# A change to a kernel

A Trainium2 kernel in Tile. Each change is traced through the code before it is run; then its result is given, and at the end why.

## The inputs

From the reference program:

~~~python
kernel_name = 'mk_adj_resnorm_d2_adj_64_78966a'
def setup_inputs(seed: int = 0):
    np.random.seed(seed)
    _w = jnp.asarray
    def _rec_inputs():
        import jax
        import jax.numpy as jnp
        _gk = jax.random.key(seed)
        x = -0.0005207 + 1.001 * jax.random.normal(jax.random.fold_in(_gk, 1), (16, 1024, 64), jnp.float32)
        _a = jax.random.bernoulli(jax.random.fold_in(_gk, 2), 0.00390625, (16, 1024, 1024))
        _a = jnp.logical_or(_a, jnp.swapaxes(_a, -1, -2))
        _a = jnp.logical_or(_a, jnp.eye(1024, dtype=bool))
        adj = _a.astype(jnp.int32)
        return x, adj
    x, adj = _rec_inputs()
    def _L0_gnn_setup():
        import jax, jax.numpy as jnp
        import numpy as np
        B, M, D, H, NBT = (256, 128, 64, 8, 5)
        NEG_SLOPE = 0.2
        key = jax.random.key(seed)
        ks = jax.random.split(key, 10)
        s = 1.0 / np.sqrt(D)
        sp = 1.0 / np.sqrt(D * H)
        return {'atom_embeddings': jax.random.normal(ks[0], (B, M, D), dtype=jnp.float32), 'edges': jax.random.randint(ks[1], (B, M, M), 0, NBT, dtype=jnp.int32), 'Wq': jax.random.normal(ks[2], (D, D * H), dtype=jnp.float32) * s, 'bq': jnp.zeros((D * H,), dtype=jnp.float32), 'Wk': jax.random.normal(ks[3], (D, D * H), dtype=jnp.float32) * s, 'bk': jnp.zeros((D * H,), dtype=jnp.float32), 'Wv': jax.random.normal(ks[4], (D, D * H), dtype=jnp.float32) * s, 'bv': jnp.zeros((D * H,), dtype=jnp.float32), 'edge_bias': jax.random.normal(ks[5], (NBT, H), dtype=jnp.float32) * 0.1, 'Wp': jax.random.normal(ks[6], (D * H, D), dtype=jnp.float32) * sp, 'bp': jnp.zeros((D,), dtype=jnp.float32)}
    _L0_gnn_all = _L0_gnn_setup()
    _L0_gnn_in = {k: v for k, v in _L0_gnn_all.items() if k in ('Wq', 'bq', 'Wk', 'bk', 'Wv', 'bv', 'edge_bias', 'Wp', 'bp', )}
    del _L0_gnn_all
    def _L1_gnn_setup():
        import jax, jax.numpy as jnp
        import numpy as np
        ALPHA = 0.2
        NEG_INF = -9000000000000000.0
        key = jax.random.key(seed)
        ks = jax.random.split(key, 6)
        B, N, F_IN, F_OUT = (4, 1024, 64, 64)
        h = jax.random.normal(ks[0], (B, N, F_IN), dtype=jnp.float32)
        adj = jax.random.randint(ks[1], (B, N, N), 0, 2, dtype=jnp.int32)
        lin_w = jax.random.normal(ks[2], (F_OUT, F_IN), dtype=jnp.float32) * (1.0 / np.sqrt(F_IN))
        lin_b = jax.random.normal(ks[3], (F_OUT,), dtype=jnp.float32) * 0.02
        W_w = jax.random.normal(ks[4], (F_OUT, 2 * F_OUT), dtype=jnp.float32) * (1.0 / np.sqrt(2 * F_OUT))
        a = jax.random.normal(ks[5], (F_OUT, 1), dtype=jnp.float32) * (1.414 / np.sqrt(F_OUT))
        return {'h': h, 'adj': adj, 'lin_w': lin_w, 'lin_b': lin_b, 'W_w': W_w, 'a': a}
    _L1_gnn_all = _L1_gnn_setup()
    _L1_gnn_in = {k: v for k, v in _L1_gnn_all.items() if k in ('lin_w', 'lin_b', 'W_w', 'a', )}
    del _L1_gnn_all
    return {
        "x": x,
        "adj": adj,
        "L0_gnn_Wq": _L0_gnn_in["Wq"],
        "L0_gnn_bq": _L0_gnn_in["bq"],
        "L0_gnn_Wk": _L0_gnn_in["Wk"],
        "L0_gnn_bk": _L0_gnn_in["bk"],
        "L0_gnn_Wv": _L0_gnn_in["Wv"],
        "L0_gnn_bv": _L0_gnn_in["bv"],
        "L0_gnn_edge_bias": _L0_gnn_in["edge_bias"],
        "L0_gnn_Wp": _L0_gnn_in["Wp"],
        "L0_gnn_bp": _L0_gnn_in["bp"],
        "L1_gnn_lin_w": _L1_gnn_in["lin_w"],
        "L1_gnn_lin_b": _L1_gnn_in["lin_b"],
        "L1_gnn_W_w": _L1_gnn_in["W_w"],
        "L1_gnn_a": _L1_gnn_in["a"],
    }
~~~

## The kernel

This version passes the check below. Parts that the changes do not touch are left out, as marked.

~~~python
from contextlib import ExitStack
import concourse.bass as bass
import concourse.tile as tile
from concourse import mybir
from concourse.bass import ds, ts
from concourse.masks import make_identity
from concourse._compat import with_exitstack
F32 = mybir.dt.float32
I32 = mybir.dt.int32
AF = mybir.ActivationFunctionType
ALU = mybir.AluOpType
NEG = -(2.0**100)
SLOPE = 0.2
EPS = 1e-5
GR = 8
SEG = 256
WIN = 34
# ... lines 18 to 27 left out
):
    nc = tc.nc
    B, N, D = x.shape
    H = edge_bias.shape[1]
    HD = H * D
    P = 128
    NT = N // P
# ... lines 35 to 38 left out
    cst = ctx.enter_context(tc.tile_pool(name="cst", bufs=1))
    dram = ctx.enter_context(tc.tile_pool(name="dram", bufs=2, space=bass.MemoryType.DRAM))
    fast = ExitStack()
    fst = fast.enter_context(tc.tile_pool(name="fst", bufs=1))
# ... lines 43 to 45 left out
    ident = cst.tile([P, P], F32, name="ident")
# ... lines 47 to 51 left out
    def sub(n):
        return slice(n * D, n * D + D)
# ... lines 54 to 59 left out
    def halves(name, cols_):
        t = fst.tile([P] + cols_, F32, tag=name, name=name)
        nc.gpsimd.memset(t, 0.0)
        return t
# ... lines 64 to 66 left out
    def head_T(w, name):
        t = tmp.tile([P, NC, D], F32, tag=name, name=name)
        for c in range(NC):
            pw = bank(f"{name}_{c}")
            nc.tensor.transpose(pw[:, 0, 0:D], w[:, ts(c, P)], ident[0:D, 0:D])
            nc.vector.tensor_copy(t[:, c, :], pw[:, 0, 0:D])
        return t
    wqT, wkT, wvT = (head_T(w, n) for w, n in ((wq_l, "wqT"), (wk_l, "wkT"), (wv_l, "wvT")))
    def columns(b, name):
        t = tmp.tile([P, NC], F32, tag=name, name=name)
        nc.sync.dma_start(t, b.rearrange("(c p) -> p c", p=P))
        return t
# ... lines 79 to 85 stand in the diff
    for h in range(H):
        c, r = h // 2, sub(h % 2)
        pw = bank(f"h_{h}")
        pc = bank(f"hc_{h}")
        for n in range(2):
            o = sub(n)
            nc.tensor.matmul(pw[o, 0, 0:D], wqT[r, c, :], wkT[r, c, :], start=True, stop=True)
            nc.tensor.matmul(pw[o, 1, 0:D], wvT[r, c, :], wp_l[r, c, :], start=True, stop=True)
# ... lines 94 to 100 stand in the diff
        nc.vector.tensor_scalar(qb[:, h : h + 1], pw[:, 2, 0:1], QS1, None, ALU.mult)
        nc.tensor.matmul(pc[0:1, 0, 0:1], bq_c[r, c : c + 1], bk_c[r, c : c + 1], start=True, stop=True)
        nc.vector.tensor_scalar(wc1[:, h : h + 1], pc[0:1, 0, 0:1], QS1, None, ALU.mult)
    eb1 = tmp.tile([1, H], F32, name="eb1")
    nc.sync.dma_start(eb1, edge_bias[1:2, :])
    nc.vector.tensor_tensor(wc1, wc1, eb1, ALU.add)
    wc_row = tmp.tile([1, 2, H, GR], F32, name="wc_row")
    for n in range(2):
        nc.vector.tensor_copy(wc_row[:, n, :, :], wc1.unsqueeze(2).to_broadcast([1, H, GR]))
    wcb = fst.tile([P, 1], F32, name="wcb")
    pw = bank("wcb")
    nc.tensor.matmul(
        pw[:, 0, 0:1], wc_row.rearrange("o n h i -> o (n h i)"), ones[0:1, 0:1], start=True, stop=True
# ... lines 114 to 119 stand in the diff
        nc.sync.dma_start(bp_c[sub(n), :], bp.unsqueeze(1))
        for c in range(NC):
# ... lines 122 to 128 stand in the diff
    nc.sync.dma_start(lb_c, lin_b.unsqueeze(1))
    pw = bank("ww")
    for n in range(2):
        nc.tensor.transpose(pw[0:D, n, 0:D], ww_l[:, ts(n, D)], ident[0:D, 0:D])
    wwT = tmp.tile([D, 2, D], F32, name="wwT")
    nc.vector.tensor_copy(wwT, pw[0:D, 0:2, 0:D])
    lin2 = halves("lin2", [2, D])
    w1h = halves("w1h", [2, D])
    w2d = fst.tile([P, D], F32, name="w2d")
    pw = bank("lin")
# ... lines 139 to 147 left out
    pw = bank("ub")
    nc.tensor.matmul(pw[0:1, 0, 0:D], lb_c, w12b, start=True, stop=True)
    ub_r = tmp.tile([1, 2, D], F32, name="ub_r")
    nc.vector.tensor_copy(ub_r[:, 0, :], pw[0:1, 0, 0:D])
    nc.sync.dma_start(ub_r[:, 1, :], lin_b.unsqueeze(0))
    rows_b = fst.tile([P, 2, D], F32, name="rows_b")
    pw = bank("rows_b")
# ... lines 155 to 168 stand in the diff
    one_i = tmp.tile([P, 1], I32, name="one_i")
    nc.vector.memset(one_i, 1)
    code_i = tmp.tile([P, 1], I32, name="code_i")
    nc.vector.tensor_scalar(ri, ri, GR - 1, None, ALU.bitwise_and)
    nc.vector.tensor_tensor(code_i, one_i, ri, ALU.logical_shift_left)
    nc.vector.tensor_scalar(code_i, code_i, LAST - 1, None, ALU.bitwise_and)
    code = fst.tile([P, 1], F32, name="code")
# ... lines 176 to 189 left out
    in_q = fst.tile([P, NQ], F32, name="in_q")
# ... lines 191 to 194 left out
    rep_q = fst.tile([P, NQ, H, GR], BF16, name="rep_q")
# ... lines 196 to 199 left out
    ident_b = fst.tile([P, P], BF16, name="ident_b")
# ... lines 201 to 207 left out
    bad = cst.tile([P, 1], F32, name="bad")
    nc.vector.memset(bad, 0.0)
    setup.close()
    CORNERS = ((0, 0), (1, 1), (0, 1), (1, 0))
    NG = N // GR
    NSEG = N // SEG
    SLOTS = P
    SHARE = 2 * WIN - CAP2
    FIRST = WIN - SHARE
    KEY = 2 * SEG
    KEPT = 40
    MULT = 4
    XX = mybir.AxisListType.X
    per = fast.enter_context(tc.tile_pool(name="g_per", bufs=1))
# ... lines 222 to 228 stand in the diff
        return ap[n * 512 : n * 512 + 512, :].rearrange("(t r) d -> r t d", r=D)
    def columns_T(ps, src):
        for t in range(NT):
            for n in range(2):
                nc.tensor.matmul(ps[sub(n), ts(t, D)], src[:, t, :], ident[:, sub(n)], start=True, stop=True)
    def rows_T(ps, src, w):
        for t in range(src.shape[1] // D):
# ... lines 236 to 242 stand in the diff
            nc.sync.dma_start(xs[sub(n), :, :], by_rows(x[b], n))
            nc.sync.dma_start(
                dg[sub(n), :], diag[n * 512 : n * 512 + 512].rearrange("(t r) -> r t", r=D)
            )
        flags = per.tile([P, 32], F32, tag="flags", name=f"flags_{b}")
# ... lines 248 to 252 left out
            ab = per.tile([P, NT, 2, SEG], BF16, tag="ab", name=f"ab_{b}_{hs}")
            for T in range(NT):
                ad = dbl.tile([P, 2, SEG], I32, tag="ad", bufs=3, name=f"ad_{b}_{hs}_{T}")
# ... lines 256 to 278 left out
        def ints(n, name):
            return per.tile([P, NSEG, n], I32, tag=name, name=f"{name}_{b}")
# ... lines 281 to 287 left out
        for j in range(MULT):
            less = ints(8, f"left{j + 1}")
# ... lines 290 to 298 left out
        src, dst = kb, ka
        for r in range(1, KEPT // 8):
# ... lines 301 to 304 left out
            src, dst = dst, src
# ... lines 306 to 310 left out
        nc.vector.tensor_copy(wv_[:, :, 0, :], lv[:, :, 0, 0:WIN])
        nc.vector.tensor_copy(wv_[:, :, 1, 0:SHARE], lv[:, :, 1, FIRST:WIN])
        nc.vector.tensor_copy(wv_[:, :, 1, SHARE:WIN], lv[:, :, 1, 0:FIRST])
        who = ints(WIN, "who")
        nc.vector.tensor_scalar(who, win, SHIFT, None, ALU.logical_shift_right)
# ... lines 316 to 322 stand in the diff
        hv = who.rearrange("p (s a) k -> p s a k", a=2)
        slot = per.tile([P, 2, CAP2], BF16, tag="slot", name=f"slot_{b}")
        nc.vector.tensor_copy(slot[:, :, 0:FIRST], hv[:, :, 0, 0:FIRST])
        nc.vector.tensor_tensor(slot[:, :, FIRST:WIN], hv[:, :, 0, FIRST:WIN], hv[:, :, 1, 0:SHARE], ALU.max)
        nc.vector.tensor_copy(slot[:, :, WIN:CAP2], hv[:, :, 1, SHARE:WIN])
        both = sml.tile([P, 2, SHARE], F32, tag="both", bufs=2, name=f"both_{b}")
# ... lines 329 to 333 left out
        rows_s = per.tile([P, NT, 2 * CAP2], BF16, tag="rows_s", name=f"rows_s_{b}")
        for n in range(2):
            for q in range(NQ):
                r = slice(D * n + GR * q, D * n + GR * q + GR)
                nc.sync.dma_start(
                    rows_s[r],
# ... lines 340 to 346 stand in the diff
        own = sml.tile([P, NT, GR], F32, tag="own", bufs=2, name=f"own_{b}")
        nc.vector.tensor_tensor(
            own, dgf.unsqueeze(2).to_broadcast([P, NT, GR]), own_i.unsqueeze(1).to_broadcast([P, NT, GR]), ALU.mult
        )
        nc.vector.tensor_scalar(mask[:, :, 2 * CAP2 : SLOTS], own, 0.0, NEG, ALU.is_equal, ALU.mult)
        nc.vector.tensor_scalar(dgf, dg, 2.0, None, ALU.is_ge)
        nc.vector.tensor_reduce(flags[:, 18:19], dgf, XX, ALU.max)
        fl = sml.tile([P, 1], F32, tag="fl", bufs=2, name=f"fl_{b}")
        nc.vector.tensor_reduce(fl, flags, XX, ALU.max)
        nc.vector.tensor_scalar(fl, fl, 0.5, None, ALU.is_ge)
# ... lines 357 to 368 stand in the diff
    def gather(b, t, layer, t3, own_T, col_d):
        nm = f"{b}_{layer}_{t}"
        cb = dbl.tile([P, NSEG, 2, NQ, WIN], BF16, tag="cb", bufs=3, name=f"cb_{nm}")
        nc.sync.dma_start(
            cb.rearrange("p s n q k -> p (s n q k)"),
            col_d[t].rearrange("s n q k -> (s n q k)").unsqueeze(0).to_broadcast([P, NSEG * 2 * NQ * WIN]),
        )
        f = []
        for j in range(2):
            fj = dbl.tile([P, NSEG, 2, NQ, WIN], BF16, tag="f", bufs=4, name=f"f_{nm}_{j}")
            nc.vector.tensor_scalar(
                fj.rearrange("p s n q k -> p (s n q k)"), cb.rearrange("p s n q k -> p (s n q k)"),
# ... lines 381 to 387 stand in the diff
        for hs in range(2):
            pg = ps_g.tile([P, NQ, CAP2], F32, tag="g", name=f"pg_{nm}_{hs}")
            for a_ in range(2):
                for j in range(2):
                    for k in range(3):
                        cuts = (0, SHARE, WIN) if a_ and j + k == 0 else (0, WIN)
                        for at, to in zip(cuts, cuts[1:]):
                            for n in range(2):
                                nc.tensor.matmul(
                                    pg[sub(n), :, FIRST * a_ + at : FIRST * a_ + to],
                                    t3[:, k, 4 * hs + 2 * a_ + j, :], f[j][:, 2 * hs + a_, n, :, at:to],
                                    start=(a_ + j + k == 0), stop=(a_ + j + k == 4),
                                )
            dst = xg[:, :, hs * CAP2 : hs * CAP2 + CAP2]
            if hs and layer:
                nc.vector.tensor_copy(dst, pg)
            else:
# ... lines 405 to 411 stand in the diff
                nc.tensor.transpose(pt[:, q, :], xg[:, 4 * m + q, :], ident)
            nc.scalar.copy(xn[:, ts(m, 4), :], pt)
        return xn
    def norm(dst, y, nm):
        mv = sml.tile([P, NT, 2], F32, tag="mv", bufs=2, name=f"mv_{nm}")
        for j in range(NT):
            s6 = sml.tile([P, 6], F32, tag="st", name=f"st_{nm}_{j}")
            nc.vector.bn_stats(s6, y[:, j, :])
            nc.vector.bn_aggr(mv[:, j, :], s6)
        sd = sml.tile([P, NT], F32, tag="sd", name=f"sd_{nm}")
        nc.scalar.activation(sd, mv[:, :, 1], AF.Sqrt, bias=eps)
        rs = sml.tile([P, NT], F32, tag="rs", name=f"rs_{nm}")
# ... lines 424 to 487 stand in the diff
                        ls[:, q, :], ls[:, q, :], AF.Exp, bias=neg[:, q : q + 1], accum_out=den[:, q : q + 1]
# ... lines 489 to 660 stand in the diff
    nc.vector.tensor_copy(any_bad, pbad[0:1, 0:1])
    fast.close()
    def all_pairs(dcst, one, two, wide, rows, small, ps_s, ps_t, ps_o):
        w_aug = []
        for n, (w, b) in enumerate(((wq, bq), (wk, bk), (wv, bv))):
# ... lines 666 to 681 left out
        pt = ps_t.tile([P, 4, P], F32, tag="t", name="pt_w")
# ... lines 683 to 694 left out
        a_win = dcst.tile([P, 62], F32, name="a_win")
# ... lines 696 to 712 left out
        step = dcst.tile([P, H], F32, name="step")
# ... lines 714 to 726 left out
            t = one.tile([D + 1, N], F32, tag="xT", name=name)
# ... lines 728 to 738 left out
        def normalise(dst, y, mv, name):
            sd = small.tile([P, NT], F32, tag="sd", name=f"sd_{name}")
            nc.scalar.activation(sd, mv[:, :, 1], AF.Sqrt, bias=eps)
            rs = small.tile([P, NT], F32, tag="rs", name=f"rs_{name}")
# ... lines 743 to 747 left out
        def transpose_into(dst, src, name):
            for c in range(NT // 4):
                pt = ps_t.tile([P, 4, P], F32, tag="t", name=f"pt_{name}_{c}")
# ... lines 751 to 756 left out
        def layer0(b, xs):
            xT = with_ones(xs, "xT0")
# ... lines 759 to 776 left out
            def kinds(T):
                oh = wide.tile([P, 4, N], F32, tag="wide", name=f"oh_{T}")
                for q in range(4):
                    ad = rows.tile([P, N], I32, tag="adj", bufs=3, name=f"ad_{T}_{q}")
                    src = adj[ds(b, 1), T * P + 32 * q : T * P + 32 * q + 32, :].rearrange("o p n -> (o p) n")
# ... lines 782 to 789 left out
            def scores(T, c):
                ss = [ps_s.tile([P, N], F32, tag="s", name=f"s_{T}_{c}_{r}") for r in range(2)]
# ... lines 792 to 806 left out
                ls, ms = [], []
                for r in range(2):
# ... lines 809 to 814 left out
                    mx = small.tile([P, 1], F32, tag="mx", name=f"mx_{T}_{c}_{r}")
                    nc.vector.tensor_tensor_reduce(
                        out=lr, in0=ss[r], in1=up, op0=ALU.add, op1=ALU.max, scale=1.0, scalar=-3.0e38,
                        accum_out=mx,
                    )
                    nm = small.tile([P, 1], F32, tag="nm", name=f"nm_{T}_{c}_{r}")
# ... lines 821 to 824 left out
            def weights(T, c, ls, ms):
                for r in range(2):
                    sm = small.tile([P, 1], F32, tag="sm", name=f"sm_{T}_{c}_{r}")
                    nc.scalar.activation(ls[r], ls[r], AF.Exp, bias=ms[r], accum_out=sm)
                    rs = small.tile([P, 1], F32, tag="ri", name=f"ri_{T}_{c}_{r}")
                    nc.vector.reciprocal(rs, sm)
                    nc.vector.tensor_scalar(ls[r], ls[r], rs, None, ALU.mult)
            def attend(T, c, ls):
                g, it = divmod(T, GI)
                if it == 0:
                    pT[c] = two.tile([P, 2, NT, GI * P], F32, tag="pT", name=f"pT_{g}_{c}")
                for r in range(2):
                    transpose_into(pT[c][:, r, :, ts(it, P)], ls[r], f"{T}_{c}_{r}")
                if it < GI - 1:
                    return
                if c == 0:
                    oT[g] = two.tile([P, NC, GI * P], F32, tag="oT", name=f"oT_{g}")
                po = ps_o.tile([P, 512], F32, tag="o", name=f"po_{g}_{c}")
                for j in range(NT):
                    for r in range(2):
                        h = 2 * c + r
                        nc.tensor.matmul(
                            po[r * D : r * D + D, : GI * P], v[:, j, h * D : h * D + D], pT[c][:, r, j, :],
                            start=(j == 0), stop=(j == NT - 1),
                        )
                nc.vector.tensor_copy(oT[g][:, c, :], po[:, : GI * P])
                if c < NC - 1:
                    return
                for i in range(GI):
                    t = g * GI + i
                    pj = ps_o.tile([P, 512], F32, tag="o", name=f"pj_{t}")
                    for cc in range(NC):
                        nc.tensor.matmul(
                            pj[:, :D], oT[g][:, cc, ts(i, P)], wp_sb[:, cc, :], start=(cc == 0), stop=False
                        )
                    nc.tensor.matmul(pj[:, :D], ones[0:1, :], bp_sb, start=False, stop=True)
                    nc.vector.tensor_tensor(y[:, t, :], pj[:, :D], xs[:, t, :], ALU.add)
                    moments(mv, y, t, f"0_{t}")
            late = None
            for g in range(NT // GI):
                for c in range(NC):
                    for it in range(GI):
                        T = g * GI + it
                        ls, ms = scores(T, c)
# ... lines 869 to 916 left out
                mx = small.tile([P, 1], F32, tag="mx", name=f"mx1_{T}")
# ... lines 918 to 921 left out
                ng = small.tile([P, 1], F32, tag="nm", name=f"nm1_{T}")
# ... lines 923 to 928 left out
            def attend(T, lr, rs):
                pT = two.tile([P, NT, P], F32, tag="pT", name=f"pT1_{T}")
                transpose_into(pT, lr, f"1_{T}")
                po = ps_o.tile([P, 512], F32, tag="o", name=f"po1_{T}")
                for j in range(NT):
                    nc.tensor.matmul(
                        po[:, :D], pT[:, j, :], hp[:, j, :], start=(j == 0), stop=(j == NT - 1)
                    )
                nc.vector.tensor_scalar(o[:, T, :], po[:, :D], rs, None, ALU.mult)
# ... lines 938 to 986 left out
    with ExitStack() as st:
        pools = [
            st.enter_context(tc.tile_pool(name=n, bufs=k))
            for n, k in (("dcst", 1), ("one", 1), ("two", 2), ("wide", 3), ("rows", 4), ("small", 6))
        ]
        pools += [
            st.enter_context(tc.tile_pool(name=n, bufs=2, space=bass.MemoryType.PSUM))
# ... lines 994 to 1002 left out
_OUTS = [((16, 1024, 64), "float32")]
def kernel(**inputs):
# ... lines 1005 to 1011 left out
    for name in _INS:
        a = _np.ascontiguousarray(inputs[name])
        arrays[f"in_{name}_dram"] = a
        args.append(nc.dram_tensor(f"in_{name}_dram", a.shape, _mybir.dt.from_np(a.dtype), kind="ExternalInput").ap())
    for i, (shape, dtype) in enumerate(_OUTS):
        dt = _mybir.dt.from_np(_np.dtype(dtype))
        args.append(nc.dram_tensor(f"out_{i}_dram", shape, dt, kind="ExternalOutput").ap())
# ... lines 1019 to 1021 left out
    got = tuple(r.results[0][f"out_{i}_dram"] for i in range(len(_OUTS)))
    return got[0]
~~~

## The check

Each version is built for the chip and then run in the instruction-level simulator with its race detector on. The run must end, and the outputs must be finite and agree with the reference within bounds. A version can fail by a data race, a semaphore race, a deadlock, NaN or inf, wrong values, a read of memory that it has not written, or a refusal by the build. The simulator fills memory that was never written with NaN and refuses most reads of bytes that still belong to an earlier tile. Tile gives a tile its slot at its first write; tiles of one tag take their slots in the order in which the code first writes them, while other ready work may be reordered; a deadlock over slots is found when the kernel is built. The race detector takes semaphore waits and drains, with what follows from them, as order. Queue order serves between TensorE's matmuls and transposes, except in the row-tile case below; on another engine it does not order a compute instruction's write after an earlier compute instruction's read, whatever the distance. It also counts as data races, when nothing orders them, two engines on one PSUM bank and 32-partition quadrant, reads included; two matmuls from different row tiles of one tiling mode into one bank and quadrant; and two Pool instructions in which different Q7 cores both read or both write the same 16 partitions, the cores being counted from each operand's start partition. A wait on an engine's compute instruction covers its earlier compute instructions. Most reads of SBUF or PSUM bytes last written under another tensor's name are refused, padding included.

## Change 1, to the kernel above

~~~diff
--- before.py
+++ after.py
@@ -79,7 +79,7 @@
     bq_c, bk_c, bv_c = (columns(b, n) for b, n in ((bq, "bq_c"), (bk, "bk_c"), (bv, "bv_c")))
     QS1 = 1.0 / float(D) ** 0.5
     aqk = halves("aqk", [2, H, D])
-    wvp = halves("wvp", [H, 2, D])
+    wvp = fst.tile([P, H, D], F32, name="wvp")
     qb = fst.tile([P, H], F32, name="qb")
     wc16 = halves("wc16", [2, GR, 2, H, GR])
     wc1 = tmp.tile([1, H], F32, name="wc1")
@@ -94,7 +94,7 @@
             nc.tensor.matmul(pw[o, 2, 0:1], wkT[r, c, :], bq_c[r, c : c + 1], start=True, stop=True)
             nc.tensor.matmul(pw[o, 3, 0:1], wqT[r, c, :], bk_c[r, c : c + 1], start=True, stop=True)
             nc.vector.tensor_scalar(aqk[o, n, h, :], pw[o, 0, 0:D], QS1, None, ALU.mult)
-            nc.vector.tensor_copy(wvp[o, h, n, :], pw[o, 1, 0:D])
+            nc.vector.tensor_copy(wvp[o, h, :], pw[o, 1, 0:D])
             for c_ in range(2):
                 for i in range(GR):
                     nc.vector.tensor_scalar(wc16[o, c_, i, c_, h, i : i + 1], pw[o, 3, 0:1], QS1, None, ALU.mult)
@@ -114,6 +114,7 @@
     )
     nc.vector.tensor_copy(wcb, pw[:, 0, 0:1])
     bpv = fst.tile([P, 1], F32, name="bpv")
+    nc.vector.memset(bpv, 0.0)
     bp_c = tmp.tile([P, 1], F32, name="bp_c")
     pw = bank("bpv")
     for n in range(2):
@@ -122,7 +123,9 @@
             nc.tensor.matmul(
                 pw[sub(n), 0, 0:1], wp_l[:, c, :], bv_c[:, c : c + 1], start=(c == 0), stop=(c == NC - 1)
             )
-    nc.vector.tensor_tensor(bpv, pw[:, 0, 0:1], bp_c, ALU.add)
+    nc.vector.tensor_tensor(bpv[0:D, :], pw[0:D, 0, 0:1], bp_c[0:D, :], ALU.add)
+    two_i = fst.tile([P, D], F32, name="two_i")
+    nc.vector.tensor_tensor(two_i, ident[:, 0:D], ident[:, D:P], ALU.add)
     lin_l = load_w(lin_w, "lin_l", D, D)
     ww_l = load_w(w_w, "ww_l", D, 2 * D)
     lb_c = tmp.tile([D, 1], F32, name="lb_c")
@@ -155,14 +158,12 @@
     nc.tensor.matmul(pw[:, 0, 0 : 2 * D], ones[0:1, :], ub_r.rearrange("o k d -> o (k d)"), start=True, stop=True)
     nc.vector.tensor_copy(rows_b.rearrange("p k d -> p (k d)"), pw[:, 0, 0 : 2 * D])
     NQ = D // GR
-    a_win = halves("a_win", [2 * P - 2 * GR])
+    a_two = halves("a_two", [2, 2, 2, GR])
     a_c = tmp.tile([P, 1], F32, name="a_c")
-    for n in range(2):
-        nc.sync.dma_start(a_c[sub(n), :], a)
-        nc.vector.tensor_scalar(
-            a_win[sub(n), P - 2 * GR + GR * n : P - GR + GR * n], a_c[sub(n), :].to_broadcast([D, GR]), 1.0 - SLOPE, None,
-            ALU.mult,
-        )
+    for c in range(2):
+        nc.sync.dma_start(a_c[sub(c), :], a)
+        for p in range(2):
+            nc.vector.tensor_scalar(a_two[sub(c), p, p, c, :], a_c[sub(c), :].to_broadcast([D, GR]), 1.0 - SLOPE, None, ALU.mult)
     NGT = P // GR
     ri = tmp.tile([P, 1], I32, name="ri")
     nc.gpsimd.iota(ri, [[0, 1]], base=0, channel_multiplier=1)
@@ -222,7 +223,7 @@
     dbl = fast.enter_context(tc.tile_pool(name="g_dbl", bufs=2))
     sml = fast.enter_context(tc.tile_pool(name="g_sml", bufs=4))
     ps_g = fast.enter_context(tc.tile_pool(name="ps_g", bufs=2, space=bass.MemoryType.PSUM))
-    ps_s = fast.enter_context(tc.tile_pool(name="ps_s0", bufs=2, space=bass.MemoryType.PSUM))
+    ps_s = fast.enter_context(tc.tile_pool(name="ps_s0", bufs=1, space=bass.MemoryType.PSUM))
     ps_p = fast.enter_context(tc.tile_pool(name="ps_p", bufs=2, space=bass.MemoryType.PSUM))
     ps_z = fast.enter_context(tc.tile_pool(name="ps_z", bufs=1, space=bass.MemoryType.PSUM))
     def by_rows(ap, n):
@@ -236,7 +237,7 @@
             for n in range(2):
                 nc.tensor.matmul(ps[sub(n), t, :], src[:, ts(t, D)], w(n), start=True, stop=True)
     def prepare(b, res):
-        xs = dbl.tile([P, NT, D], F32, tag="xs", name=f"xs_{b}")
+        xs = dbl.tile([P, NT, D], F32, tag="xs", bufs=3, name=f"xs_{b}")
         dg = sml.tile([P, NT], I32, tag="dg", bufs=2, name=f"dg_{b}")
         diag = adj[b].rearrange("r c -> (r c)")[0 : N * N : N + 1]
         for n in range(2):
@@ -316,7 +317,7 @@
         nc.vector.tensor_scalar(win, win, KEY - 1, None, ALU.bitwise_and)
         col = per.tile([P, NSEG, WIN], BF16, tag="col", name=f"col_{b}")
         nc.vector.scalar_tensor_tensor(col, who, 0.5, win, ALU.is_ge, ALU.mult)
-        col_d = dram.tile([NT, NSEG, 2, NQ, WIN], BF16, tag="col_d", name=f"col_d_{b}")
+        col_d = dram.tile([NT, NSEG, 2, NQ, WIN], BF16, tag="col_d", bufs=4, name=f"col_d_{b}")
         for n in range(2):
             for s in range(NSEG):
                 nc.sync.dma_start(col_d[:, s, n], col[sub(n), s, :])
@@ -340,7 +341,7 @@
                     slot_d[sub(n), :].rearrange("(t q) k -> q t k", q=NQ)[q].unsqueeze(0)
                     .to_broadcast([GR, NT, 2 * CAP2]),
                 )
-        mask = dbl.tile([P, NT, SLOTS], BF16, tag="mask", bufs=3, name=f"mask_{b}")
+        mask = dbl.tile([P, NT, SLOTS], BF16, tag="mask", bufs=4, name=f"mask_{b}")
         nc.vector.tensor_scalar(mask[:, :, 0 : 2 * CAP2], rows_s, code, NEG, ALU.not_equal, ALU.mult)
         dgf = sml.tile([P, NT], F32, tag="dgf", bufs=2, name=f"dgf_{b}")
         nc.vector.tensor_scalar(dgf, dg, 1.0, None, ALU.is_ge)
@@ -357,12 +358,12 @@
         nc.vector.tensor_tensor(bad, bad, fl, ALU.max)
         res[b] = (xs, col_d, mask)
     def thirds(src, tag, nm):
-        t3 = dbl.tile([P, 3, NT, D], BF16, tag=tag, name=f"{tag}_{nm}")
+        t3 = dbl.tile([P, 3, NT, D], BF16, tag=tag, bufs=3, name=f"{tag}_{nm}")
         rest = src
+        less = per.tile([P, NT, D], F32, tag="less", name=f"less_{tag}_{nm}")
         for k in range(3):
             nc.gpsimd.tensor_copy(t3[:, k, :, :], rest)
             if k < 2:
-                less = dbl.tile([P, NT, D], F32, tag="less", name=f"less_{tag}_{nm}_{k}")
                 nc.gpsimd.tensor_tensor(less, rest, t3[:, k, :, :], ALU.subtract)
                 rest = less
         return t3
@@ -381,7 +382,7 @@
                 jrow[:, j : j + 1], None, ALU.is_equal,
             )
             f.append(fj)
-        xg = dbl.tile([P, NQ, SLOTS], F32, tag="xg", bufs=4, name=f"xg_{nm}")
+        xg = dbl.tile([P, NQ, SLOTS], F32, tag=f"xg{layer}", bufs=2, name=f"xg_{nm}")
         nc.gpsimd.tensor_copy(
             xg[:, :, 2 * CAP2 : SLOTS], own_T[:, ts(t, D)].rearrange("p (q i) -> p q i", i=GR)
         )
@@ -405,7 +406,7 @@
                 nc.scalar.copy(dst, pg)
         return xg
     def by_slots(xg, nm):
-        xn = dbl.tile([P, NQ, P], F32, tag="xn", bufs=4, name=f"xn_{nm}")
+        xn = dbl.tile([P, NQ, P], F32, tag=f"xn{nm[0]}", bufs=2, name=f"xn_{nm}")
         for m in range(2):
             pt = ps_p.tile([P, 4, P], F32, tag="p", name=f"pt_{nm}_{m}")
             for q in range(4):
@@ -424,64 +425,70 @@
         nc.vector.reciprocal(rs, sd)
         nc.gpsimd.tensor_tensor(dst, y, mv[:, :, 0:1].to_broadcast([P, NT, D]), ALU.subtract)
         nc.gpsimd.tensor_tensor(dst, dst, rs.unsqueeze(2).to_broadcast([P, NT, D]), ALU.mult)
-    def layer0(b, xs, col_d, mask, res):
-        t3 = thirds(xs, "x3", f"0_{b}")
-        xT = dbl.tile([P, 512], F32, tag="xT", name=f"xT_{b}")
-        px = ps_g.tile([P, 512], F32, tag="g", name=f"px_{b}")
-        columns_T(px, xs)
-        nc.scalar.copy(xT, px)
-        rowc = dbl.tile([P, 2, NG // 4], F32, tag="rowc", name=f"rowc_{b}")
-        prc = [ps_g.tile([P, NG // 4], F32, tag="g", name=f"prc_{b}_{n}") for n in range(2)]
-        for j in range(2 * GR):
+    class Layer0:
+        def __init__(self, b):
+            self.b, (self.xs, self.col_d, self.mask) = b, edges[b]
+            self.t3 = thirds(self.xs, "x3", f"0_{b}")
+            self.xT = dbl.tile([P, 512], F32, tag="xT0", name=f"xT_{b}")
+            px = ps_g.tile([P, 512], F32, tag="g", name=f"px_{b}")
+            columns_T(px, self.xs)
+            nc.scalar.copy(self.xT, px)
+            self.mx = dbl.tile([P, 2, NG // 4], F32, tag="mx", name=f"mx_{b}")
+            self.y = dbl.tile([P, NT, D], F32, tag="y", name=f"y0_{b}")
+            self.xg, self.qp, self.xn, self.ls, self.w, self.zT = {}, {}, {}, {}, {}, {}
+        def constants(self):
+            b = self.b
+            self.rowc = dbl.tile([P, 2, NG // 4], F32, tag="rowc", name=f"rowc_{b}")
+            prc = [ps_g.tile([P, NG // 4], F32, tag="g", name=f"prc_{b}_{n}") for n in range(2)]
+            for j in range(2 * GR):
+                for n in range(2):
+                    nc.tensor.matmul(
+                        prc[n], wc16[sub(n), j // GR, j % GR, :, :, :].rearrange("p c h i -> p (c h i)"),
+                        self.xT[sub(n), :].rearrange("p (g j) -> p j g", j=2 * GR)[:, j, :],
+                        start=(j == 0), stop=(j == 2 * GR - 1),
+                    )
             for n in range(2):
-                nc.tensor.matmul(
-                    prc[n], wc16[sub(n), j // GR, j % GR, :, :, :].rearrange("p c h i -> p (c h i)"),
-                    xT[sub(n), :].rearrange("p (g j) -> p j g", j=2 * GR)[:, j, :],
-                    start=(j == 0), stop=(j == 2 * GR - 1),
-                )
-        for n in range(2):
-            nc.vector.tensor_scalar(rowc[:, n, :], prc[n], wcb, None, ALU.add)
-        mx = dbl.tile([P, 2, NG // 4], F32, tag="mx", name=f"mx_{b}")
-        y = dbl.tile([P, NT, D], F32, tag="y", name=f"y0_{b}")
-        yield
-        zTs = {}
-        def fetch(t):
-            xg = gather(b, t, 0, t3, xT, col_d)
-            qp = dbl.tile([P, NQ, H, GR], F32, tag="qp", name=f"qp_{b}_{t}")
-            pq = ps_g.tile([P, H, D], F32, tag="g", name=f"pq_{b}_{t}")
+                nc.vector.tensor_scalar(self.rowc[:, n, :], prc[n], wcb, None, ALU.add)
+        def fetch(self, t):
+            nm = f"{self.b}_{t}"
+            self.xg[t] = gather(self.b, t, 0, self.t3, self.xT, self.col_d)
+            qp = dbl.tile([P, NQ, H, GR], F32, tag="qp", name=f"qp_{nm}")
+            pq = ps_g.tile([P, H, D], F32, tag="g", name=f"pq_{nm}")
             for h in range(H):
                 for n in range(2):
-                    nc.tensor.matmul(pq[sub(n), h, :], aqk[:, n, h, :], xT[:, ts(t, D)], start=True, stop=True)
+                    nc.tensor.matmul(pq[sub(n), h, :], aqk[:, n, h, :], self.xT[:, ts(t, D)], start=True, stop=True)
             nc.vector.tensor_tensor(
                 qp.rearrange("p q h i -> p h q i"), pq.rearrange("p h (q i) -> p h q i", i=GR),
                 qb.unsqueeze(2).unsqueeze(3).to_broadcast([P, H, NQ, GR]), ALU.add,
             )
-            return xg, qp
-        def weigh(t, xg, qp):
-            ls_ = []
-            ss_ = [ps_s.tile([P, 4, SLOTS], F32, tag="s", name=f"s_{b}_{t}_{n}") for n in range(2)]
+            self.qp[t] = qp
+        def weigh(self, t):
+            xg, qp = self.xg[t], self.qp.pop(t)
+            both = ps_s.tile([P, 2, 4, SLOTS], F32, tag="s", name=f"s_{self.b}_{t}")
             for k in range(2):
                 for p in range(4):
                     for n, c_ in CORNERS:
                         q = 2 * p + c_
-                        w, src = (rep_q[sub(n), q, :, :], mask[sub(n), t, :]) if k else (qp[sub(n), q, :, :], xg[sub(n), q, :])
+                        w, src = (
+                            (rep_q[sub(n), q, :, :], self.mask[sub(n), t, :]) if k else (qp[sub(n), q, :, :], xg[sub(n), q, :])
+                        )
                         nc.tensor.matmul(
-                            ss_[n][sub(c_), p, :], w.rearrange("p h i -> p (h i)"), src,
+                            both[sub(c_), n, p, :], w.rearrange("p h i -> p (h i)"), src,
                             start=(k + p == 0), stop=(k + p == 4),
                         )
+            self.ls[t] = []
             for n in range(2):
-                nm = f"{b}_{t}_{n}"
-                ss = ss_[n]
+                nm = f"{self.b}_{t}_{n}"
                 at = 4 * t
                 sc = dbl.tile([P, 4, SLOTS], F32, tag="sc", name=f"sc_{nm}")
                 nc.vector.tensor_tensor(
-                    sc, ss, rowc[:, n, at : at + 4].unsqueeze(2).to_broadcast([P, 4, SLOTS]), ALU.add
+                    sc, both[:, n, :, :], self.rowc[:, n, at : at + 4].unsqueeze(2).to_broadcast([P, 4, SLOTS]), ALU.add
                 )
                 ls = dbl.tile([P, 4, SLOTS], F32, tag="ls", bufs=4, name=f"ls_{nm}")
                 nc.vector.scalar_tensor_tensor(ls, sc, SLOPE, sc, ALU.mult, ALU.max)
-                nc.vector.tensor_reduce(mx[:, n, at : at + 4], ls, XX, ALU.max)
+                nc.vector.tensor_reduce(self.mx[:, n, at : at + 4], ls, XX, ALU.max)
                 neg = sml.tile([P, 4], F32, tag="neg", name=f"neg_{nm}")
-                nc.vector.tensor_scalar(neg, mx[:, n, at : at + 4], -1.0, None, ALU.mult)
+                nc.vector.tensor_scalar(neg, self.mx[:, n, at : at + 4], -1.0, None, ALU.mult)
                 den = sml.tile([P, 4], F32, tag="den", name=f"den_{nm}")
                 for q in range(4):
                     nc.scalar.activation(
@@ -489,172 +496,211 @@
                     )
                 nc.vector.reciprocal(den, den)
                 nc.gpsimd.tensor_tensor(ls, ls, den.unsqueeze(2).to_broadcast([P, 4, SLOTS]), ALU.mult)
-                ls_.append(ls)
-            return ls_, by_slots(xg, f"0_{b}_{t}")
-        def attend(t, ls_, xn):
-            zz = ps_z.tile([P, NQ, D], F32, tag="z", name=f"z_{b}_{t}")
-            w_ = []
-            for n in range(2):
-                nm = f"{b}_{t}_{n}"
+                self.ls[t].append(ls)
+        def turn(self, t):
+            self.xn[t] = by_slots(self.xg.pop(t), f"0_{self.b}_{t}")
+        def turn_weights(self, t):
+            self.w[t] = []
+            for n, ls in enumerate(self.ls.pop(t)):
+                nm = f"{self.b}_{t}_{n}"
                 pt = ps_p.tile([P, 4, P], F32, tag="p", name=f"pp_{nm}")
                 for p in range(4):
-                    nc.tensor.transpose(pt[:, p, :], ls_[n][:, p, :], ident)
+                    nc.tensor.transpose(pt[:, p, :], ls[:, p, :], ident)
                 w = dbl.tile([P, 4, P], F32, tag="w", bufs=3, name=f"w_{nm}")
                 nc.scalar.copy(w, pt)
-                w_.append(w)
+                self.w[t].append(w)
+        def attend(self, t):
+            xn, w_ = self.xn.pop(t), self.w.pop(t)
+            zz = ps_z.tile([P, NQ, D], F32, tag="z", name=f"z_{self.b}_{t}")
             for q in range(NQ):
                 for n in range(2):
                     nc.tensor.matmul(
                         zz[sub(n), q, :], xn[:, q, sub(n)], w_[n][:, q // 2, sub(q % 2)], start=True, stop=True
                     )
             if t % 2 == 0:
-                zTs[t // 2] = dbl.tile([P, H, 2, NQ, GR], F32, tag="zT", name=f"zT_{b}_{t}")
-            zT = zTs[t // 2]
-            nc.scalar.copy(zT[:, :, t % 2, :, :].rearrange("p h q i -> p q h i"), zz.rearrange("p q (h i) -> p q h i", i=GR))
-            if t % 2:
-                po = ps_g.tile([P, P], F32, tag="g", name=f"po_{b}_{t}")
-                for h in range(H):
+                self.zT = dbl.tile([P, H, 2, NQ, GR], F32, tag="zT", bufs=1, name=f"zT_{self.b}_{t}")
+            nc.scalar.copy(
+                self.zT[:, :, t % 2, :, :].rearrange("p h q i -> p q h i"), zz.rearrange("p q (h i) -> p q h i", i=GR)
+            )
+        def heads(self, t):
+            po = ps_s.tile([P, 2, 4, SLOTS], F32, tag="s", name=f"po_{self.b}_{t}")
+            for h in range(H // 2):
+                for n, c_ in CORNERS:
                     nc.tensor.matmul(
-                        po, wvp[:, h, :, :].rearrange("p n d -> p (n d)"), zT[:, h, :, :, :].rearrange("p o q i -> p (o q i)"),
-                        start=(h == 0), stop=(h == H - 1),
+                        po[sub(c_), n, 0, :], wvp[sub(n), 2 * h + c_, :],
+                        self.zT[sub(n), 2 * h + c_, :, :, :].rearrange("p o q i -> p (o q i)"),
+                        start=(h == 0), stop=(h == H // 2 - 1),
                     )
-                aT = dbl.tile([P, P], F32, tag="aT", name=f"aT_{b}_{t}")
-                nc.scalar.activation(aT, po, AF.Identity, bias=bpv)
-                pr = ps_g.tile([P, 2, D], F32, tag="g", name=f"pr_{b}_{t}")
-                rows_T(pr, aT, lambda n: ident[:, sub(n)])
-                nc.vector.tensor_tensor(y[:, t - 1 : t + 1, :], pr, xs[:, t - 1 : t + 1, :], ALU.add)
-        got, put = {}, {}
-        for t in range(NT + 2):
-            if t < NT:
-                got[t] = fetch(t)
-            if 0 <= t - 1 < NT:
-                put[t - 1] = weigh(t - 1, *got.pop(t - 1))
-            if t >= 2:
-                attend(t - 2, *put.pop(t - 2))
-            yield
-        low = sml.tile([P, 1], F32, tag="low", bufs=2, name=f"low_{b}")
-        nc.vector.tensor_reduce(low, mx.rearrange("p n g -> p (n g)"), XX, ALU.min)
-        nc.vector.tensor_scalar(low, low, NEG / 100.0, None, ALU.is_lt)
-        nc.vector.tensor_tensor(bad, bad, low, ALU.max)
-        x1 = dbl.tile([P, NT, D], F32, tag="x1", name=f"x1_{b}")
-        norm(x1, y, f"0_{b}")
-        res[b] = x1
-    def layer1(b, x1, col_d, mask):
-        t3 = thirds(x1, "x3", f"1_{b}")
-        px = ps_g.tile([P, 512], F32, tag="g", name=f"px1_{b}")
-        columns_T(px, x1)
-        xT = dbl.tile([P, 512], F32, tag="xT", name=f"xT1_{b}")
-        nc.scalar.copy(xT, px)
-        pu = ps_g.tile([P, NT, D], F32, tag="g", name=f"pu_{b}")
-        for t in range(NT):
-            for n in range(2):
-                nc.tensor.matmul(pu[sub(n), t, :], xT[:, ts(t, D)], w1h[:, n, :], start=True, stop=True)
-        u = per.tile([P, NT, D], F32, tag="u", name=f"u_{b}")
-        nc.vector.tensor_tensor(u, pu, rows_b[:, 0:1, :].to_broadcast([P, NT, D]), ALU.add)
-        rden = dbl.tile([P, NT], F32, tag="rden", name=f"rden_{b}")
-        o_ = per.tile([P, NT, D], F32, tag="o", name=f"o_{b}")
-        yield
-        def fetch(t):
-            nm = f"{b}_{t}"
+            self.aT = dbl.tile([P, 2, P], F32, tag="aT", name=f"aT_{self.b}_{t}")
+            nc.scalar.activation(self.aT, po[:, :, 0, :], AF.Identity, bias=bpv)
+        def rows(self, t):
+            pr = ps_g.tile([P, 2, D], F32, tag="g", name=f"pr_{self.b}_{t}")
+            for o in range(2):
+                for n in range(2):
+                    nc.tensor.matmul(pr[sub(n), o, :], self.aT[:, n, ts(o, D)], two_i, start=True, stop=True)
+            nc.vector.tensor_tensor(self.y[:, t - 1 : t + 1, :], pr, self.xs[:, t - 1 : t + 1, :], ALU.add)
+        def end(self):
+            low = sml.tile([P, 1], F32, tag="low", bufs=2, name=f"low_{self.b}")
+            nc.vector.tensor_reduce(low, self.mx.rearrange("p n g -> p (n g)"), XX, ALU.min)
+            nc.vector.tensor_scalar(low, low, NEG / 100.0, None, ALU.is_lt)
+            nc.vector.tensor_tensor(bad, bad, low, ALU.max)
+            x1 = dbl.tile([P, NT, D], F32, tag="x1", name=f"x1_{self.b}")
+            norm(x1, self.y, f"0_{self.b}")
+            return x1
+    class Layer1:
+        def __init__(self, b, x1):
+            self.b, self.x1, (_, self.col_d, self.mask) = b, x1, edges[b]
+            px = ps_g.tile([P, 512], F32, tag="g", name=f"px1_{b}")
+            columns_T(px, x1)
+            self.xT = dbl.tile([P, 512], F32, tag="xT1", name=f"xT1_{b}")
+            nc.scalar.copy(self.xT, px)
+            self.t3 = thirds(x1, "x3", f"1_{b}")
+            self.rden = dbl.tile([P, NT], F32, tag="rden", name=f"rden_{b}")
+            self.o = dbl.tile([P, NT, D], F32, tag="o", name=f"o_{b}")
+            self.xg, self.xn, self.e, self.r, self.rows_, self.aT = {}, {}, {}, {}, {}, {}
+        def sums(self):
+            pu = ps_g.tile([P, NT, D], F32, tag="g", name=f"pu_{self.b}")
+            for t in range(NT):
+                for n in range(2):
+                    nc.tensor.matmul(pu[sub(n), t, :], self.xT[:, ts(t, D)], w1h[:, n, :], start=True, stop=True)
+            self.u = dbl.tile([P, NT, D], F32, tag="u", name=f"u_{self.b}")
+            nc.vector.tensor_tensor(self.u, pu, rows_b[:, 0:1, :].to_broadcast([P, NT, D]), ALU.add)
+        def fetch(self, t):
+            nm = f"{self.b}_{t}"
             ub = dbl.tile([P, NQ, D], F32, tag="ub", name=f"ub_{nm}")
             nc.gpsimd.tensor_tensor(
-                ub, u[:, t, :].unsqueeze(1).to_broadcast([P, NQ, D]), in_q.unsqueeze(2).to_broadcast([P, NQ, D]),
+                ub, self.u[:, t, :].unsqueeze(1).to_broadcast([P, NQ, D]), in_q.unsqueeze(2).to_broadcast([P, NQ, D]),
                 ALU.mult,
             )
             rw = dbl.tile([P, SLOTS], F32, tag="rw", name=f"rw_{nm}")
-            nc.vector.tensor_scalar(rw, mask[:, t, :], 0.0, None, ALU.is_equal)
-            return ub, rw, gather(b, t, 1, t3, xT, col_d)
-        def weigh(t, ub, rw, xg):
-            nm = f"{b}_{t}"
-            acc = ps_z.tile([P, 512], F32, tag="e", name=f"e_{nm}")
-            pe = acc[:, 0:SLOTS]
-            pz_ = [ps_s.tile([P, 4, SLOTS], F32, tag="s", name=f"pz_{nm}_{n}") for n in range(2)]
+            nc.vector.tensor_scalar(rw, self.mask[:, t, :], 0.0, None, ALU.is_equal)
+            self.rows_[t] = ub, rw
+            self.xg[t] = gather(self.b, t, 1, self.t3, self.xT, self.col_d)
+        def project(self, t):
+            xg, (ub, rw) = self.xg[t], self.rows_.pop(t)
+            pz = ps_s.tile([P, 2, 4, SLOTS], F32, tag="s", name=f"pz_{self.b}_{t}")
             for n, c_ in CORNERS:
                 nc.tensor.matmul(
-                    pz_[n][sub(c_), :, :], w2d[sub(n), :],
+                    pz[sub(c_), n, :, :], w2d[sub(n), :],
                     xg[sub(n), :, :].rearrange("p (g c) k -> p c g k", c=2)[:, c_, :, :], start=True, stop=False,
                 )
             for p in range(4):
                 for n, c_ in CORNERS:
                     nc.tensor.matmul(
-                        pz_[n][sub(c_), p, :], ub[sub(n), 2 * p + c_, :], rw[sub(n), :], start=False, stop=(p == 3)
+                        pz[sub(c_), n, p, :], ub[sub(n), 2 * p + c_, :], rw[sub(n), :], start=False, stop=(p == 3)
                     )
+            self.r[t] = []
             for n in range(2):
-                pz = pz_[n]
-                r = dbl.tile([P, 4, SLOTS], F32, tag="r", bufs=3, name=f"r_{nm}_{n}")
-                nc.scalar.activation(r, pz, AF.Relu)
-                nc.vector.scalar_tensor_tensor(r, pz, SLOPE / (1.0 - SLOPE), r, ALU.mult, ALU.add)
-                for p in range(4):
-                    at = P - 2 * GR - D * n - 2 * GR * p
-                    nc.tensor.matmul(pe, a_win[:, at : at + P], r[:, p, :], start=(n + p == 0), stop=False)
-            nc.tensor.matmul(pe, ident_b, mask[:, t, :], start=False, stop=True)
+                r = dbl.tile([P, 4, SLOTS], F32, tag="r", bufs=3, name=f"r_{self.b}_{t}_{n}")
+                nc.scalar.activation(r, pz[:, n, :, :], AF.Relu)
+                nc.vector.scalar_tensor_tensor(r, pz[:, n, :, :], SLOPE / (1.0 - SLOPE), r, ALU.mult, ALU.add)
+                self.r[t].append(r)
+        def turn(self, t):
+            self.xn[t] = by_slots(self.xg.pop(t), f"1_{self.b}_{t}")
+        def weigh(self, t):
+            nm = f"{self.b}_{t}"
+            pe = ps_z.tile([P, SLOTS], F32, tag="e", name=f"e_{nm}")
+            r = self.r.pop(t)
+            for k in range(3):
+                for f in range(4):
+                    o = slice(32 * f, 32 * f + 32)
+                    if k < 2:
+                        w, src = a_two[:, k, :, :, :].rearrange("p k c i -> p (k c i)"), r[f // 2][:, 2 * (f % 2) + k, :]
+                    else:
+                        w, src = ident_b[:, o], self.mask[:, t, :]
+                    nc.tensor.matmul(pe[o, :], w, src, start=(k == 0), stop=(k == 2))
             m1 = sml.tile([P, 1], F32, tag="m1", name=f"m1_{nm}")
             nc.vector.tensor_reduce(m1, pe, XX, ALU.max)
             nc.vector.tensor_scalar(m1, m1, -1.0, None, ALU.mult)
             e = dbl.tile([P, SLOTS], F32, tag="e", name=f"e_{nm}")
-            nc.scalar.activation(e, pe, AF.Exp, bias=m1, accum_out=rden[:, t : t + 1])
-            return e, acc, by_slots(xg, f"1_{b}_{t}")
-        def attend(t, e, acc, xn):
-            nm = f"{b}_{t}"
+            nc.scalar.activation(e, pe, AF.Exp, bias=m1, accum_out=self.rden[:, t : t + 1])
+            self.e[t] = e
+        def turn_weights(self, t):
+            nm = f"{self.b}_{t}"
             pt = ps_p.tile([P, 4, P], F32, tag="p", name=f"pt1_{nm}")
-            nc.tensor.transpose(pt[:, 0, :], e, ident)
+            nc.tensor.transpose(pt[:, 0, :], self.e[t], ident)
             eT = dbl.tile([P, P], F32, tag="eT", name=f"eT_{nm}")
             nc.vector.tensor_copy(eT, pt[:, 0, :])
-            pa = acc[:, 256 : 256 + D]
+            self.e[t] = eT
+        def attend(self, t):
+            nm = f"{self.b}_{t}"
+            xn, eT = self.xn.pop(t), self.e.pop(t)
+            pa = ps_g.tile([P, D], F32, tag="g", name=f"pa_{nm}")
             for q in range(NQ):
                 for n in range(2):
                     nc.tensor.matmul(
                         pa[sub(n), ts(q, GR)], xn[:, q, sub(n)], eT[:, D * n + GR * q : D * n + GR * q + GR],
                         start=True, stop=True,
                     )
-            aT = dbl.tile([P, D], F32, tag="aT1", name=f"aT1_{nm}")
-            nc.scalar.copy(aT, pa)
-            pr = acc[:, 384 : 384 + D].unsqueeze(1)
-            rows_T(pr, aT, lambda n: lin2[:, n, :])
+            self.aT[t] = dbl.tile([P, D], F32, tag="aT1", name=f"aT1_{nm}")
+            nc.scalar.copy(self.aT[t], pa)
+        def rows(self, t):
+            nm = f"{self.b}_{t}"
+            pr = ps_g.tile([P, 1, D], F32, tag="g", name=f"pr1_{nm}")
+            rows_T(pr, self.aT.pop(t), lambda n: lin2[:, n, :])
             rs = sml.tile([P, 1], F32, tag="rs1", name=f"rs1_{nm}")
-            nc.vector.reciprocal(rs, rden[:, t : t + 1])
+            nc.vector.reciprocal(rs, self.rden[:, t : t + 1])
             nc.vector.scalar_tensor_tensor(
-                o_[:, t, :], pr[:, 0, :], rs, rows_b[:, 1, :], ALU.mult, ALU.add
+                self.o[:, t, :], pr[:, 0, :], rs, rows_b[:, 1, :], ALU.mult, ALU.add
             )
-        got, put = {}, {}
-        for t in range(NT + 2):
-            if t >= 2:
-                attend(t - 2, *put.pop(t - 2))
-            if t < NT:
-                got[t] = fetch(t)
-            if 0 <= t - 1 < NT:
-                put[t - 1] = weigh(t - 1, *got.pop(t - 1))
-            yield
-        y = dbl.tile([P, NT, D], F32, tag="y", name=f"y1_{b}")
-        ex = per.tile([P, NT, D], F32, tag="u", name=f"ex_{b}")
-        nc.vector.tensor_scalar(ex, o_, 0.0, None, ALU.min)
-        nc.scalar.activation(ex, ex, AF.Exp)
-        nc.vector.tensor_scalar(o_, o_, 0.0, None, ALU.max)
-        nc.vector.scalar_tensor_tensor(y, ex, -1.0, o_, ALU.add, ALU.add)
-        nc.gpsimd.tensor_tensor(y, y, x1, ALU.add)
-        norm(o_, y, f"1_{b}")
-        for n in range(2):
-            nc.sync.dma_start(by_rows(out[b], n), o_[sub(n), :, :])
-    edges, x1s = {}, {}
+        def end(self):
+            b, o = self.b, self.o
+            y = per.tile([P, NT, D], F32, tag="y1", name=f"y1_{b}")
+            ex = per.tile([P, NT, D], F32, tag="ex", name=f"ex_{b}")
+            nc.vector.tensor_scalar(ex, o, 0.0, None, ALU.min)
+            nc.scalar.activation(ex, ex, AF.Exp)
+            nc.vector.tensor_scalar(o, o, 0.0, None, ALU.max)
+            nc.vector.scalar_tensor_tensor(y, ex, -1.0, o, ALU.add, ALU.add)
+            nc.gpsimd.tensor_tensor(y, y, self.x1, ALU.add)
+            norm(o, y, f"1_{b}")
+            for n in range(2):
+                nc.sync.dma_start(by_rows(out[b], n), o[sub(n), :, :])
+    LAG = NT + 4
+    edges, l0, l1 = {}, {}, {}
+    pieces = {}
+    def at(layers, step, name):
+        b, t = divmod(step, NT)
+        if b in layers:
+            getattr(layers[b], name)(t)
     for _ in prepare(0, edges):
         pass
-    for b in range(B + 1):
-        work = []
-        if b < B:
-            xs, col_d, mask = edges[b]
-            work.append(layer0(b, xs, col_d, mask, x1s))
-        if b:
-            work.append(layer1(b - 1, x1s[b - 1], *edges[b - 1][1:]))
-        layers = list(work)
+    l0[0] = Layer0(0)
+    l0[0].constants()
+    for g in range(NT * B + LAG + 3):
+        at(l1, g - LAG - 3, "rows")
+        if (g - 3) % 2:
+            at(l0, g - 3, "rows")
+        at(l0, g - 1, "weigh")
+        at(l0, g, "fetch")
+        at(l1, g - LAG - 1, "project")
+        at(l0, g - 1, "turn")
+        at(l1, g - LAG - 1, "turn")
+        at(l0, g - 2, "turn_weights")
+        at(l1, g - LAG - 2, "turn_weights")
+        at(l1, g - LAG - 1, "weigh")
+        at(l1, g - LAG, "fetch")
+        at(l0, g - 2, "attend")
+        at(l1, g - LAG - 2, "attend")
+        if (g - 2) % 2:
+            at(l0, g - 2, "heads")
+        b, t = divmod(g, NT)
+        if t == 2 and 0 < b <= B:
+            l1[b - 1] = Layer1(b - 1, l0.pop(b - 1).end())
+        if t == 3 and 0 < b <= B:
+            l1[b - 1].sums()
+        if t == 6 and b > 1:
+            l1.pop(b - 2).end()
         if b + 1 < B:
-            work.append(prepare(b + 1, edges))
-        while work:
-            for w in list(work):
-                try:
-                    for _ in range(1 if w in layers else 3):
-                        next(w)
-                except StopIteration:
-                    work.remove(w)
+            if t == 0:
+                pieces[b + 1] = prepare(b + 1, edges)
+            for _ in range(3 if t < 3 else 2):
+                next(pieces[b + 1], None)
+            if t == 6:
+                for _ in pieces[b + 1]:
+                    pass
+                l0[b + 1] = Layer0(b + 1)
+            if t == 7:
+                l0[b + 1].constants()
     any_bad = cst.tile([1, 1], I32, name="any_bad")
     pbad = ps_g.tile([P, 512], F32, tag="g", name="pbad")
     nc.tensor.matmul(pbad[0:1, 0:1], bad, ones[:, 0:1], start=True, stop=True)
~~~

### Trace

1. Hunks in order.
 - `wvp` becomes `[P, H, D]`; its copy loses index `n`.
 - `bpv` is memset and only its lower half is added; `two_i` is new.
 - `a_win` becomes `a_two` `[P,2,2,2,GR]`.
 - `ps_s` goes to bufs=1.
 - Depths: `xs` 3, `col_d` 4, `mask` 4, `x3` 3; `less` moves to `per`.
 - Tags: `xg{layer}` 2, `xn{nm[0]}` 2, `xT0`/`xT1`.
 - The generators become classes `Layer0`/`Layer1`; `s` tiles are two banks; `zT` bufs=1; `aT` is `[P,2,P]`.
 - `pa`, `pr` move to tag `g`; `u`, `o` move to `dbl`; `y1`, `ex` are in `per`.
 - The driver becomes one loop over g with LAG = 12.

2. PSUM space. `g` takes 2 banks. `[P,2,4,SLOTS]` F32 is 2·4·128·4 = 4096 B, so `s` takes 2 banks at bufs=1. `p` takes 2; `z` and `e` take one each. The total is exactly 8, and SLOTS = 2·CAP2 + 8 = 128 gives CAP2 = 60, so `pg` is 1920 B and fits.

3. Can two row tiles meet in one bank? In `weigh`, operands start at `sub(n)` and the output is `both[sub(c_), n, p, :]`; one n is 4·128·4 = 2048 B, so row tile n owns bank n. `project` writes `pz[sub(c_), n, ...]` and `heads` writes `po[sub(c_), n, 0, :]`, with the same assignment. `prc[n]` are separate tiles. No pair meets.

4. Accumulation flags. In `weigh`, `start=(k + p == 0)` falls once per (n, c_), and the Trainium skill's PSUM page puts the clear at bank × written quadrants; four corners give four disjoint regions. `heads` starts each corner at h = 0. In `Layer1.weigh` each f is one quadrant, started at k = 0 and continued at k = 1, 2. No group clears another.

5. Values of `pe`. `r[n]` holds partitions 64c + d at index p, with q = 2p + c. Target row is 64n + 8q + i = 64n + 16p + 8c + i. With n = f//2 and p = 2(f%2)+k this is 32f + 16k + 8c + i. `a_two[:, k]` has columns (k', c, i), nonzero only for k' = k on rows `sub(c)`, hence column 16k + 8c + i. This matches. `ident_b[:, o]` selects the mask rows of the same quadrant.

6. Values of `heads`/`rows`. `zT[sub(n), h]` times `wvp[sub(n), h, :]` gives Wv·Wp for head h; even heads land on partitions 0–63, odd ones on 64–127. `two_i` has ones at (d, d) and (64+d, d), so `aT[:, n, ts(o, D)]` against it sums both halves into `pr[sub(n), o, :]`. Is the bias added twice? `bpv` is zero above D, so once. `aT` reads partitions all written by the four corners.

7. Unwritten bytes. `wvp[o, h, :]` is written for both n and all h. `a_two` starts from `halves`' memset. `bpv` is memset first. `two_i` is full width. All precede their reads.

8. Driver, first trips. g = 0: only `fetch(0)` on `l0[0]`; negative steps give b = -1, absent from the dicts. At t = 6 the rest of `prepare(1)` is drained and `Layer0(1)` built; at t = 7 `constants` writes `rowc`, read first by `weigh` at g = 9. `Layer0(0)` ends at g = 10: the same trip starts with `rows` of step 7 (odd), so all of `y` is written.

9. Middle. `Layer1(b)` is built at 8b+10, `sums` at 8b+11, first `fetch` at 8b+12, last `rows` at 8b+22, and `end` later in that same trip. Last trip: range is 128+15 = 143, so g = 142 = 8·17+6 runs `rows` of step 127 and pops 15. `Layer1(15)` is made at g = 130. No layer is missed.

10. Slot cycles. Which tile outlives its depth?
 - `xs_b` lasts to 8b+10 and is needed beside b+1, b+2: three.
 - `mask_b` lasts to 8b+20; block b+4 starts at 8b+24.
 - `col_d_b` lasts to 8b+19, also below 8b+24.
 - `x3`: L0_b is made at 8b-2 and reuses L1_{b-3}, last read at 8b-5; L1_b at 8b+10 reuses L0_b, last read at 8b+7.
 - `xg0`: `fetch(g)` comes before `turn(g-1)`, but after `turn(g-2)` of the previous trip, so two.
 - `ls`: two from g-1 plus two from g-2, four.
 - `xn`: two. `zT`: read by `heads` before the next even `attend`.
 - `u`, `o`, `x1`, `rden`, `rowc`, `y`, `mx` need at most two.
 No first write waits on a release that lies later in the code.

11. Slots of `g` and `s`. Each such tile is consumed directly after its matmuls; `prc` needs both `g` slots at once and its two `rowc` writes need nothing later. `s` with one slot only serialises. `r` has three slots and `weigh` frees two per trip. A build deadlock finds no cycle.

12. `less` updated in place on Pool: `tensor_tensor(less, rest, t3[:, k], ...)` with rest = less at k = 1. Output and input are the same addresses from partition 0, so each core stays on its own 16. The preceding copy reads `less`, and this instruction needs that copy's `t3`, an edge that orders the overwrite too.

13. Readers on one bank. `pe`: VectorE's reduce feeds `m1`, which ACT's Exp needs. `pz`: Relu writes `r`, which VectorE's op needs; n = 1 is another bank. `po` is read by ACT alone. The former shared `acc` bank is gone.

14. SBUF growth in bytes: wvp -2048, a_two -704, two_i +256, xs +2048, mask +2048, x3 +3072, less -2048, xT +4096, u +2048, o +2048, y1 +2048, ex +2048, zT -4096, aT +1024: about +11.8 KB. Printed `dbl` tiles come to roughly 161 KB, constants about 19 KB, printed `per` tiles about 18 KB, against about 208 KiB. The prepare lines left out hold further tiles, so the total cannot be formed; the printed part fits.

15. Legality. `pe[o, :]` starts at 0/32/64/96, allowed column tiles; `two_i`'s inputs share partition 0; ACT's `po[:, :, 0, :]` spans two banks, which the skill's advanced-details page allows in one instruction.

16. No fault follows from the printed lines. The riskiest new access is the one-slot two-bank `s` tile shared by three stages, closed by `both[sub(c_), n, p, :]` keeping row tile n in bank n. The residual risk is SBUF space through unseen tiles. A pass is forecast.

Verdict before the run: it passes the check (chance of passing: 77 in 100).

### Result

The version passed the check.

## Why change 1 passed

A near version deadlocked:

~~~text
DeadlockException: Deadlock detected!
Tile less_x3_0_0_1_890 (needed by I-891, InstTensorTensor from kernel.py::367) is waiting for a slot of tag 'less' of pool 'g_dbl' (bufs=1); all of that tag's slots are held by less_x3_0_0_0_887.
Tile xs_3_5510 (needed by I-5512, InstDMACopy from kernel.py::244) is waiting for a slot of tag 'xs' of pool 'g_dbl' (bufs=3); all of that tag's slots are held by xs_0_669, xs_1_1034, xs_2_2875.
Tile xg_0_0_2_1319 (needed by I-1320, InstTensorCopy from kernel.py::386) is waiting for a slot of tag 'xg0' of pool 'g_dbl' (bufs=2); all of that tag's slots are held by xg_0_0_0_957, xg_0_0_1_1135.
[cut]
~~~

From that version to this one:

~~~diff
--- before.py
+++ after.py
@@ -361,8 +361,8 @@
         t3 = dbl.tile([P, 3, NT, D], BF16, tag=tag, bufs=3, name=f"{tag}_{nm}")
         rest = src
+        less = per.tile([P, NT, D], F32, tag="less", name=f"less_{tag}_{nm}")
         for k in range(3):
             nc.gpsimd.tensor_copy(t3[:, k, :, :], rest)
             if k < 2:
-                less = dbl.tile([P, NT, D], F32, tag="less", bufs=1, name=f"less_{tag}_{nm}_{k}")
                 nc.gpsimd.tensor_tensor(less, rest, t3[:, k, :, :], ALU.subtract)
                 rest = less
~~~

The tightest place is `less` in `thirds`. At k = 1 the subtraction reads `rest`, which is the k = 0 remainder, and writes the next remainder.

The near version named a fresh `dbl` tile with `bufs=1` for each k. The instruction needing `less_x3_0_0_1_890` then had to read `less_x3_0_0_0_887`, holder of the only slot. That slot is released only after its readers, and this instruction is one of them, so it waits on itself. The message names exactly this pair. The `xs_3` and `xg_0_0_2` waits are likely consequences: without `t3` the gathers of `Layer0(0)` cannot finish. No program was built, so nothing reached a chip.

This version writes `less = per.tile(...)` once, before the loop, and both subtractions use that tile: k = 1 overwrites it in place and asks for no second slot. The copy that reads `less` precedes the overwrite, because the subtraction reads that copy's `t3[:, k, :, :]`. A later call's first write waits only for accesses earlier in the code.

The starting kernel also made a tile per k, but `dbl`'s default of two slots protected it.

The deciding rule comes from the message and the stated slot behaviour: a tile takes its slot at first write, and a holder keeps it until its last use, here a read, has finished.

The trace in hindsight. The forecast was right. Step 12 came nearest to the deciding place: it established that the in-place subtraction is ordered after the copy that reads `less`. It did not ask about the slot. Step 10 listed lifetimes for `xs`, `mask`, `col_d`, `x3` and others but left `less` out, closing with a blanket sentence that happens to hold for it.

One detail of step 8 is false: at g = 0 the steps passed for `l1`, from -15 to -12, give b = -2 and not -1; that key is absent from the dicts too, so the conclusion stands. The bank total of 8, the 1920 B of `pg`, the trip numbers 8b+10 to 8b+22, the last trip 142, the growth of 11840 B and the 161088 B of printed `dbl` tiles all recount correctly.

Step 14 left the space total open because of left-out lines; the passing build settles that it fits.

To carry over. When a change cuts a tag's depth or moves a scratch tile, check each instruction that reads one tile of the tag while first writing another: with one slot it waits on itself, unless both steps use a single tile updated in place.
